# Expert loop: weight-remainder splits gathered on VectorE, gated activation done as one ScalarE function

A Trainium2 kernel in raw Bass, reviewed for correctness before it was run.

## The reference

~~~python
import numpy as np
import jax
import jax.numpy as jnp
def _softmax(x, axis=-1):
    return jax.nn.softmax(x, axis=axis)
def _gelu(x):
    return jax.nn.gelu(x, approximate=True)
def _silu(x):
    return jax.nn.silu(x)
def _sigmoid(x):
    return jax.nn.sigmoid(x)
def _layernorm(x, axis=-1, eps=1e-05):
    m = jnp.mean(x, axis=axis, keepdims=True)
    v = jnp.var(x, axis=axis, keepdims=True)
    return (x - m) / jnp.sqrt(v + eps)
def _scatter_add(tgt, idx, src, axis=0):
    return tgt.at[idx].add(src)
def _segment_sum(src, seg, n):
    return jax.ops.segment_sum(src, seg, n)
kernel_name = 'mk_gnn_ffn_d1_gnn_r8_d09e81'
def setup_inputs(seed: int=0):
    np.random.seed(seed)
    _w = jnp.asarray
    def _rec_inputs():
        import jax
        import jax.numpy as jnp
        _gk = jax.random.key(seed)
        x = -0.0005963 + 1.001 * jax.random.normal(jax.random.fold_in(_gk, 1), (384, 1024), jnp.float32)
        src = jax.random.randint(jax.random.fold_in(_gk, 2), (6144,), 0, 384, jnp.int32)
        dst = jnp.minimum((384 * jax.random.uniform(jax.random.fold_in(_gk, 3), (6144,)) ** 2.0).astype(jnp.int32), 3071)
        _o = jnp.argsort(dst, stable=True)
        src = src[_o]
        dst = dst[_o]
        edge_type_5 = jax.random.randint(jax.random.fold_in(_gk, 12), (6144,), 0, 5, jnp.int32)
        return (x, src, dst, edge_type_5)
    x, src, dst, edge_type_5 = _rec_inputs()
    def _L0_gnn_setup():
        import jax, jax.numpy as jnp
        import numpy as np
        N = 384
        E = 12288
        IN_F = 1024
        OUT_F = 1024
        H = 16
        D = OUT_F // H
        NUM_ETYPES = 4
        def _build_mask(edge_index, edge_type, edge_type_weights, dtype):
            src, dst = (edge_index[0], edge_index[1])
            w = jax.nn.softplus(edge_type_weights)
            mask = jnp.full((N, N), -jnp.inf, dtype=dtype)
            mask = mask.at[src, dst].set(w[edge_type - 1])
            diag = jnp.diagonal(mask)
            idx = jnp.arange(N)
            mask = mask.at[idx, idx].set(jnp.where(jnp.isneginf(diag), w[3], diag))
            return mask
        key = jax.random.key(seed)
        ks = jax.random.split(key, 20)
        p = lambda k, shape: jax.random.normal(k, shape, dtype=jnp.float32) * 0.02
        return {'x': jax.random.normal(ks[0], (N, IN_F), dtype=jnp.float32), 'edge_index': jax.random.randint(ks[1], (2, E), 0, N), 'edge_type': jax.random.randint(ks[2], (E,), 1, NUM_ETYPES + 1), 'edge_type_weights': jnp.ones((NUM_ETYPES,), jnp.float32) + 0.1 * jax.random.normal(ks[3], (NUM_ETYPES,), dtype=jnp.float32), 'wq': p(ks[4], (OUT_F, IN_F)), 'bq': p(ks[5], (OUT_F,)), 'wk': p(ks[6], (OUT_F, IN_F)), 'bk': p(ks[7], (OUT_F,)), 'wv': p(ks[8], (OUT_F, IN_F)), 'bv': p(ks[9], (OUT_F,)), 'wiq': p(ks[10], (OUT_F, OUT_F)), 'biq': p(ks[11], (OUT_F,)), 'wik': p(ks[12], (OUT_F, OUT_F)), 'bik': p(ks[13], (OUT_F,)), 'wiv': p(ks[14], (OUT_F, OUT_F)), 'biv': p(ks[15], (OUT_F,)), 'wo': p(ks[16], (OUT_F, OUT_F)), 'bo': p(ks[17], (OUT_F,))}
    _L0_gnn_all = _L0_gnn_setup()
    _L0_gnn_in = {k: v for k, v in _L0_gnn_all.items() if k in ('edge_type_weights', 'wq', 'bq', 'wk', 'bk', 'wv', 'bv', 'wiq', 'biq', 'wik', 'bik', 'wiv', 'biv', 'wo', 'bo')}
    del _L0_gnn_all
    def _L0_ffn_setup():
        import jax, jax.numpy as jnp
        import numpy as np
        D, H, E, K = (1024, 512, 8, 2)
        B, T = (2, 256)
        def _layernorm(x, g, b, eps=1e-05):
            mu = jnp.mean(x, axis=-1, keepdims=True)
            var = jnp.mean(jnp.square(x - mu), axis=-1, keepdims=True)
            return (x - mu) * jax.lax.rsqrt(var + eps) * g + b
        def _expert(x, g, b, W1, b1, W2, b2, Wo, bo):
            x = _layernorm(x, g, b)
            x1 = x @ W1 + b1
            x2 = jnp.clip(x @ W2 + b2, -20.0, 20.0)
            hidden = jnp.clip(x1 * (x2 * jax.nn.sigmoid(x2)), -10000.0, 10000.0)
            return jnp.clip(hidden @ Wo + bo, -10000.0, 10000.0)
        key = jax.random.key(seed)
        ks = jax.random.split(key, 6)
        s = 0.02
        return {'x': jax.random.normal(ks[0], (B, T, D), jnp.float32), 'ln_g': jnp.ones((D,), jnp.float32), 'ln_b': jnp.zeros((D,), jnp.float32), 'router_w': jax.random.normal(ks[1], (D, E), jnp.float32) * s, 'eg': jnp.ones((E, D), jnp.float32), 'eb': jnp.zeros((E, D), jnp.float32), 'W1': jax.random.normal(ks[2], (E, D, H), jnp.float32) * s, 'b1': jnp.zeros((E, H), jnp.float32), 'W2': jax.random.normal(ks[3], (E, D, H), jnp.float32) * s, 'b2': jnp.zeros((E, H), jnp.float32), 'Wo': jax.random.normal(ks[4], (E, H, D), jnp.float32) * s, 'bo': jnp.zeros((E, D), jnp.float32)}
    _L0_ffn_all = _L0_ffn_setup()
    _L0_ffn_in = {k: v for k, v in _L0_ffn_all.items() if k in ('ln_g', 'ln_b', 'router_w', 'eg', 'eb', 'W1', 'b1', 'W2', 'b2', 'Wo', 'bo')}
    del _L0_ffn_all
    return {'x': x, 'src': src, 'dst': dst, 'edge_type_5': edge_type_5, 'L0_gnn_edge_type_weights': _L0_gnn_in['edge_type_weights'], 'L0_gnn_wq': _L0_gnn_in['wq'], 'L0_gnn_bq': _L0_gnn_in['bq'], 'L0_gnn_wk': _L0_gnn_in['wk'], 'L0_gnn_bk': _L0_gnn_in['bk'], 'L0_gnn_wv': _L0_gnn_in['wv'], 'L0_gnn_bv': _L0_gnn_in['bv'], 'L0_gnn_wiq': _L0_gnn_in['wiq'], 'L0_gnn_biq': _L0_gnn_in['biq'], 'L0_gnn_wik': _L0_gnn_in['wik'], 'L0_gnn_bik': _L0_gnn_in['bik'], 'L0_gnn_wiv': _L0_gnn_in['wiv'], 'L0_gnn_biv': _L0_gnn_in['biv'], 'L0_gnn_wo': _L0_gnn_in['wo'], 'L0_gnn_bo': _L0_gnn_in['bo'], 'L0_ffn_ln_g': _L0_ffn_in['ln_g'], 'L0_ffn_ln_b': _L0_ffn_in['ln_b'], 'L0_ffn_router_w': _L0_ffn_in['router_w'], 'L0_ffn_eg': _L0_ffn_in['eg'], 'L0_ffn_eb': _L0_ffn_in['eb'], 'L0_ffn_W1': _L0_ffn_in['W1'], 'L0_ffn_b1': _L0_ffn_in['b1'], 'L0_ffn_W2': _L0_ffn_in['W2'], 'L0_ffn_b2': _L0_ffn_in['b2'], 'L0_ffn_Wo': _L0_ffn_in['Wo'], 'L0_ffn_bo': _L0_ffn_in['bo']}
def reference(x, src, dst, edge_type_5, L0_gnn_edge_type_weights, L0_gnn_wq, L0_gnn_bq, L0_gnn_wk, L0_gnn_bk, L0_gnn_wv, L0_gnn_bv, L0_gnn_wiq, L0_gnn_biq, L0_gnn_wik, L0_gnn_bik, L0_gnn_wiv, L0_gnn_biv, L0_gnn_wo, L0_gnn_bo, L0_ffn_ln_g, L0_ffn_ln_b, L0_ffn_router_w, L0_ffn_eg, L0_ffn_eb, L0_ffn_W1, L0_ffn_b1, L0_ffn_W2, L0_ffn_b2, L0_ffn_Wo, L0_ffn_bo):
    import jax
    import jax.numpy as jnp
    def _L0_gnn_ref(x, edge_index, edge_type, edge_type_weights, wq, bq, wk, bk, wv, bv, wiq, biq, wik, bik, wiv, biv, wo, bo):
        import jax, jax.numpy as jnp
        import numpy as np
        N = 384
        E = 12288
        IN_F = 1024
        OUT_F = 1024
        H = 16
        D = OUT_F // H
        NUM_ETYPES = 4
        def _build_mask(edge_index, edge_type, edge_type_weights, dtype):
            src, dst = (edge_index[0], edge_index[1])
            w = jax.nn.softplus(edge_type_weights)
            mask = jnp.full((N, N), -jnp.inf, dtype=dtype)
            mask = mask.at[src, dst].set(w[edge_type - 1])
            diag = jnp.diagonal(mask)
            idx = jnp.arange(N)
            mask = mask.at[idx, idx].set(jnp.where(jnp.isneginf(diag), w[3], diag))
            return mask
        q = x @ wq.T + bq
        k = x @ wk.T + bk
        v = x @ wv.T + bv
        q2 = (q @ wiq.T + biq).reshape(N, H, D).transpose(1, 0, 2)
        k2 = (k @ wik.T + bik).reshape(N, H, D).transpose(1, 0, 2)
        v2 = (v @ wiv.T + biv).reshape(N, H, D).transpose(1, 0, 2)
        mask = _build_mask(edge_index, edge_type, edge_type_weights, x.dtype)
        scale = 1.0 / np.sqrt(D).astype(np.float32)
        scores = jnp.einsum('hnd,hmd->hnm', q2, k2) * scale + mask[None]
        attn = jax.nn.softmax(scores, axis=-1)
        out = jnp.einsum('hnm,hmd->hnd', attn, v2)
        out = out.transpose(1, 0, 2).reshape(N, OUT_F)
        return out @ wo.T + bo
    def _L0_ffn_ref(x, ln_g, ln_b, router_w, eg, eb, W1, b1, W2, b2, Wo, bo):
        import jax, jax.numpy as jnp
        import numpy as np
        D, H, E, K = (1024, 512, 8, 2)
        B, T = (2, 256)
        def _layernorm(x, g, b, eps=1e-05):
            mu = jnp.mean(x, axis=-1, keepdims=True)
            var = jnp.mean(jnp.square(x - mu), axis=-1, keepdims=True)
            return (x - mu) * jax.lax.rsqrt(var + eps) * g + b
        def _expert(x, g, b, W1, b1, W2, b2, Wo, bo):
            x = _layernorm(x, g, b)
            x1 = x @ W1 + b1
            x2 = jnp.clip(x @ W2 + b2, -20.0, 20.0)
            hidden = jnp.clip(x1 * (x2 * jax.nn.sigmoid(x2)), -10000.0, 10000.0)
            return jnp.clip(hidden @ Wo + bo, -10000.0, 10000.0)
        Bb, Tt, Dd = x.shape
        xf = _layernorm(x.reshape(-1, Dd), ln_g, ln_b)
        N = xf.shape[0]
        logits = xf @ router_w
        scores, idx = jax.lax.top_k(logits, K)
        gate = jax.nn.softmax(scores, axis=-1)
        gates_e = jnp.zeros((N, E), xf.dtype).at[jnp.arange(N)[:, None], idx].add(gate)
        def body(acc, p):
            gcol, g, b, w1, bb1, w2, bb2, wo, bbo = p
            return (acc + gcol[:, None] * _expert(xf, g, b, w1, bb1, w2, bb2, wo, bbo), None)
        out, _ = jax.lax.scan(body, jnp.zeros_like(xf), (gates_e.T, eg, eb, W1, b1, W2, b2, Wo, bo))
        return out.reshape(Bb, Tt, Dd)
    edge_index = jnp.stack([src, dst])
    x = x + _L0_gnn_ref(_layernorm(x, axis=-1), edge_index, edge_type_5, L0_gnn_edge_type_weights, L0_gnn_wq, L0_gnn_bq, L0_gnn_wk, L0_gnn_bk, L0_gnn_wv, L0_gnn_bv, L0_gnn_wiq, L0_gnn_biq, L0_gnn_wik, L0_gnn_bik, L0_gnn_wiv, L0_gnn_biv, L0_gnn_wo, L0_gnn_bo)
    x = x + _L0_ffn_ref(_layernorm(x, axis=-1)[None], L0_ffn_ln_g, L0_ffn_ln_b, L0_ffn_router_w, L0_ffn_eg, L0_ffn_eb, L0_ffn_W1, L0_ffn_b1, L0_ffn_W2, L0_ffn_b2, L0_ffn_Wo, L0_ffn_bo)[0]
    return x
_drawn_inputs = setup_inputs
def setup_inputs(seed=0):
    import zlib
    import numpy as np
    out = dict(_drawn_inputs(seed))
    spreads = {'L0_ffn_ln_g': (1.0, 0.2),
     'L0_ffn_ln_b': (0.0, 0.1),
     'L0_ffn_eg': (1.0, 0.6),
     'L0_ffn_eb': (0.0, 0.702),
     'L0_ffn_b1': (0.0, 0.646),
     'L0_ffn_b2': (0.0, 0.625),
     'L0_ffn_bo': (0.0, 0.1)}
    factors = {'L0_gnn_edge_type_weights': 6.319,
     'L0_gnn_wq': 4.013,
     'L0_gnn_bq': 8.0,
     'L0_gnn_wk': 4.129,
     'L0_gnn_bk': 8.0,
     'L0_gnn_bv': 6.33,
     'L0_gnn_wiq': 4.087,
     'L0_gnn_biq': 8.0,
     'L0_gnn_wik': 4.203,
     'L0_gnn_bik': 8.0,
     'L0_gnn_biv': 3.586}
    for name, (base, spread) in spreads.items():
        noise = np.random.default_rng([zlib.crc32(name.encode()), seed]).standard_normal(out[name].shape)
        drawn = base * np.exp(spread * noise) if base else spread * noise
        out[name] = jnp.asarray(drawn.astype(out[name].dtype))
    for name, factor in factors.items():
        out[name] = (out[name] * factor).astype(out[name].dtype)
    return out
~~~

## The kernel before

This version passed the check below.

Parts that the change does not touch are left out, as marked.

~~~python
from contextlib import ExitStack, contextmanager
import numpy as np
import concourse.bass as bass
from concourse import mybir
from concourse.alu_op_type import AluOpType as ALU
F32 = mybir.dt.float32
F32R = mybir.dt.float32r
F16 = mybir.dt.float16
I32 = mybir.dt.int32
U32 = mybir.dt.uint32
ACT = mybir.ActivationFunctionType
AX = mybir.AxisListType.X
P = 128
N = 384
NT = N // P
D = 1024
KT = D // P
HEADS = 16
HD = D // HEADS
EDGES = 6144
EG = EDGES // P
NE = 8
HF = 512
HT = HF // P
EPS = 1e-5
NEG = -1e30
BIG = 3.0e38
CK = 4
CW = 512
CE = CK * CW
GNN_CHUNKS = 7 * 4
EXP_CHUNKS = 6
CAP = P
WARM_UP = 24
WIN = 2
PIECE = 12
def expert_order():
    order = []
    for e in range(NE + 1):
        if e < NE:
            order += [(e, 0), (e, 1), (e, 2), (e, 3)]
        if e > 0:
            order += [(e - 1, 4), (e - 1, 5)]
    return order
EXPERT_ORDER = expert_order()
LO_ON_POOL = (1, 4)
CHUNKS = GNN_CHUNKS + len(EXPERT_ORDER)
RAWS = 7
OUT_LAST = GNN_CHUNKS - 1
LNB_FREE = OUT_LAST + 8
XF_FREE = LNB_FREE + 1
UP_LAST = CHUNKS - 5
SLOT = [c % 3 for c in range(OUT_LAST)] + [4] + [(3, 0, 1, 2, 4)[j % 5] for j in range(len(EXPERT_ORDER))]
RAW = [c % 3 if c < OUT_LAST else (c - OUT_LAST) % 5 if c < LNB_FREE else (5, 6, 3, 4, 0, 1, 2)[(c - LNB_FREE) % RAWS] for c in range(CHUNKS)]
FIRST = GNN_CHUNKS + 5
LAST = (NE - 2, NE - 1)
POOL_LO = {c for c in range(FIRST, CHUNKS - 3) if (c - FIRST) % 6 in LO_ON_POOL} | {CHUNKS - 2}
def nth(c):
    return sum(1 for k in range(c + 1) if (k in POOL_LO) == (c in POOL_LO))
def before(c):
    return max((p + 1 for p in range(c) if SLOT[p] == SLOT[c]), default=0)
def raw_before(c):
    return max((p for p in range(c) if RAW[p] == RAW[c]), default=None)
def raw_loads(c):
    return sum(1 for p in range(c + 1) if RAW[p] == RAW[c])
def gnn_ffn(nc, x, src, dst, ety, srcb, dstb, ew, wg, bcols, bo, lng, lnb, rw, egc, ebc, wf, b1, b2, be, out):
    ctx = ExitStack()
    with ctx:
        def sem(name):
            return ctx.enter_context(nc.semaphore(name))
        def psum(name, shape, dt=F32):
            return ctx.enter_context(nc.psum_tensor(name, shape, dt))
        def sb(stack, name, shape, dt):
            return stack.enter_context(nc.sbuf_tensor(name, shape, dt))
        raw = sb(ctx, "raw", [P, 3, CE], F32)
        hi = [sb(ctx, f"hi{s}", [P, CE], F32R) for s in range(3)]
        lo = [sb(ctx, f"lo{s}", [P, CE], F32R) for s in range(3)]
        ident = sb(ctx, "ident", [P, P], F32)
        small = sb(ctx, "small", [P, 70], F32)
# ... lines 80 to 108 left out
        with ExitStack() as ffn:
# ... lines 110 to 133 left out
            with ExitStack() as router:
                xft = sb(router, "xft", [P, KT, P], F32)
            raws += [raw5[:, :], xfb[:, NT - 1:NT + 1, :].rearrange("p a d -> p (a d)")]
            hh = sb(ffn, "hh", [P, CW], F32)
            with ExitStack() as router2:
# ... lines 139 to 158 left out
            fr = sb(ffn, "fr", [P, NT, 8], F32)
        zbuf = nc.dram_tensor("z_rows", (N, D), F32, kind="Internal").ap()
        ybuf = nc.dram_tensor("y_rows", (LAST[0] * CAP, D), F32, kind="Internal").ap()
        mbuf = nc.dram_tensor("mask_rows", (N * N + WIN * P, 1), F32, kind="Internal").ap()
        mask_rows = mbuf[0:N * N, :].rearrange("(t p j) o -> p t (j o)", t=NT, p=P)
        ps = psum("ps", [P, 8, CW])
        B = [ps[:, i, :] for i in range(8)]
        raw_ready = [sem(f"raw_ready{s}") for s in range(RAWS)]
        hi_done, lo_done, chunk_used = sem("hi_done"), sem("lo_done"), sem("chunk_used")
        pool_lo_done = sem("pool_lo_done")
        x_in = [sem(f"x_in{t}") for t in range(NT)]
        edges_in, bias_in, keys_in = sem("edges_in"), sem("bias_in"), [sem("keys_in0"), sem("keys_in1")]
        consts_ready = sem("consts_ready")
        stats_ready, rstd_ready, pool_chain = sem("stats_ready"), sem("rstd_ready"), sem("pool_chain")
        normed, x_turned, x_hi, x_lo = sem("normed"), sem("x_turned"), sem("x_hi"), sem("x_lo")
        dve_chain, act_chain = sem("dve_chain"), sem("act_chain")
        bank_hi, group_evacuated = sem("bank_hi"), sem("group_evacuated")
        types_ready, base_filled, base_ready, base_stored = sem("types_ready"), sem("base_filled"), sem("base_ready"), sem("base_stored")
        places_ready, scattered, mask_in = sem("places_ready"), sem("scattered"), sem("mask_in")
# ... lines 178 to 182 left out
        proj_ready, resid_in = sem("proj_ready"), sem("resid_in")
        stored = sem("stored")
        ffn_in, rows_in, ffn_consts, rows_ready = sem("ffn_in"), sem("rows_in"), sem("ffn_consts"), sem("rows_ready")
        resid_ready, var_ready, xf_ready, fr_ready, z_ready = sem("resid_ready"), sem("var_ready"), sem("xf_ready"), sem("fr_ready"), sem("z_ready")
        xf_turned, xft_ready, logits_ready, z_stored = sem("xf_turned"), sem("xft_ready"), sem("logits_ready"), sem("z_stored")
        gap_ready, gates_ready, sel_ready, pos_ready = sem("gap_ready"), sem("gates_ready"), sem("sel_ready"), sem("pos_ready")
        slot_oh_ready, tok_summed, tok_ready, rows_u_ready = sem("slot_oh_ready"), sem("tok_summed"), sem("tok_ready"), sem("rows_u_ready")
        gathered, sel_set = [sem("gathered0"), sem("gathered1")], sem("sel_set")
        xg_turned, xg_scaled, xg_hi_done, xg_lo_done = sem("xg_turned"), sem("xg_scaled"), sem("xg_hi_done"), sem("xg_lo_done")
        x2_clipped, sig_done, h_ready, h_turned, ht_hi_done, ht_lo_done = (
            sem("x2_clipped"), sem("sig_done"), sem("h_ready"), sem("h_turned"), sem("ht_hi_done"), sem("ht_lo_done"))
        y_ready, y_stored = sem("y_ready"), [sem("y_stored0"), sem("y_stored1")]
        y_rows_in = [[sem(f"y_rows_in{j}_{t}") for t in range(NT)] for j in range(2)]
        last_oh, last_oh_turned, last_oh_ready = sem("last_oh"), sem("last_oh_turned"), sem("last_oh_ready")
        slot_gates, y_half, y_hi_done, y_lo_done = sem("slot_gates"), sem("y_half"), sem("y_hi_done"), sem("y_lo_done")
        rows_scaled, tile_added, last_summed, out_ready = sem("rows_scaled"), sem("tile_added"), sem("last_summed"), sem("out_ready")
        most_ready, over_raw, over_cols_in = sem("most_ready"), [sem(f"over_raw{s}") for s in range(3)], sem("over_cols_in")
        over_w_hi, over_w_lo, over_expert, over_z_in = sem("over_w_hi"), sem("over_w_lo"), sem("over_expert"), sem("over_z_in")
        over_sel, over_turned, over_hi, over_lo = sem("over_sel"), sem("over_turned"), sem("over_hi"), sem("over_lo")
        over_up, over_clipped, over_sig, over_h = sem("over_up"), sem("over_clipped"), sem("over_sig"), sem("over_h")
        over_scaled, over_h_turned, over_h_hi, over_h_lo, over_down, over_added = (
            sem("over_scaled"), sem("over_h_turned"), sem("over_h_hi"), sem("over_h_lo"), sem("over_down"), sem("over_added"))
        over_dve = sem("over_dve")
        def f0(e):
            return GNN_CHUNKS + 6 * e - 2
        def up_chunks(e):
            return f0(e) + (2 if e == 0 else 0)
        stat = small[:, 0:36].rearrange("p (t k) -> p t k", t=NT)
        mv = small[:, 36:42].rearrange("p (t k) -> p t k", t=NT)
# ... lines 212 to 217 left out
        HALVES = [(m, h) for m in range(6) for h in range(2)]
        NAMES = ["v1", "v2", "k1", "k2", "q1", "q2"]
        GATHERS = [(0, 0), (0, 1), (1, 0), (1, 1), (2, 0), (2, 1)]
        YG_SLOT = [0, 2, 4, 1, 3, 5]
        last_rows = raws[RAW[UP_LAST]][:, 0:2 * NT * P].rearrange("p (e t s) -> p e t s", e=2, t=NT)
        last_slots = hi[SLOT[UP_LAST]][:, D:D + 2 * NT * P].rearrange("p (e t s) -> p e t s", e=2, t=NT)
        y_hi = [hi[SLOT[c]][:, 0:D] for c in (UP_LAST, UP_LAST + 1)]
        y_lo = [lo[SLOT[c]][:, 0:D] for c in (UP_LAST, UP_LAST + 1)]
        slot_gate = r3[:, 7, 0:2]
        lg, eq, ranked, oh1, gates, oh2, pos, tmp, posm, over_gate = (r8[:, j, :, :] for j in range(10))
        SUM_BANKS = [(0, 1), (5, 6), (2, 7)]
        def banks(group):
            return B[0:4] if group % 2 == 0 else B[4:8]
        X_HALVES = [(half, t) for half in range(2) for t in range(NT)]
        def x_bank(t, half):
            return B[4 * half + t]
        def f32(ap):
            return ap.bitcast(F32)
        def wait_lo(engine, c):
            engine.wait_ge(pool_lo_done if c in POOL_LO else lo_done, nth(c))
        @contextmanager
        def crowded(engine, at_end=None):
            engine.wait_ge(most_ready, 1)
            tokens = engine.value_load(most[0:1, 0:1])
            with engine.If(tokens > CAP):
                with engine.Fori(0, NE) as e:
                    yield e
                if at_end is not None:
                    engine.wait_ge(*at_end)
        block = ctx.enter_context(nc.Block())
        @block.sync
        def _(sp):
# ... lines 250 to 252 left out
            def load(c):
                if raw_before(c) is not None:
                    wait_lo(sp, raw_before(c))
                srcw = wg[c] if c < GNN_CHUNKS else wf[EXPERT_ORDER[c - GNN_CHUNKS][0], EXPERT_ORDER[c - GNN_CHUNKS][1]]
                sp.dma_start(raws[RAW[c]], srcw).then_inc(raw_ready[RAW[c]], 16)
            for c in range(GNN_CHUNKS + 2):
                load(c)
# ... lines 260 to 292 left out
            with crowded(sp, at_end=(over_added, NE * (NT - 1))) as e:
                sp.wait_ge(over_expert, e + 1)
                sp.wait_ge(over_sel, e + 1)
                for j in range(EXP_CHUNKS):
                    if j >= 3:
                        sp.wait_ge(over_w_lo, e * EXP_CHUNKS + (j - 2))
                    sp.dma_start(raws[j % 3], wf[bass.ds(e, 1), j].rearrange("o p c -> (o p) c")).then_inc(over_raw[j % 3], 16)
                for j, a in enumerate((egc, ebc)):
                    sp.dma_start(over_cols[:, j, :], a[:, bass.ds(e, 1), :].rearrange("p o k -> p (o k)")).then_inc(over_cols_in, 16)
# ... lines 302 to 311 left out
        def _(pool):
# ... lines 313 to 335 left out
            for g in range(EG):
                pool.wait_ge(places_ready, g // PIECE + 1)
                if g and g % WIN == 0:
                    pool.wait_ge(scattered, 16 * g)
                pool.indirect_dma_start(out=mbuf[:, :], out_offset=bass.IndirectOffsetOnAxis(ap=bits[:, 1, g:g + 1], axis=0),
                                        in_=colf[:, 5, g:g + 1], in_offset=None).then_inc(scattered, 16)
            pool.wait_ge(scattered, 16 * EG)
            pool.dma_start(mask8[:, :, :], mask_rows).then_inc(mask_in, 16)
            for h in range(HEADS):
                pool.wait_ge(first_inverse, h + 1)
                pool.tensor_scalar(pr[:, h % 2, 0, :], pr[:, h % 2, 0, :], rinv[:, h % 2, 0:1], None,
                                   ALU.mult).then_inc(first_normalised, 1)
            pool.wait_ge(o_ready, HEADS)
# ... lines 349 to 363 left out
            pool.iota(r8[:, 11, :, :], pattern=[[0, NT], [CAP, NE]], base=0, channel_multiplier=0,
                      allow_small_or_imprecise_dtypes=True).then_inc(ffn_consts, 1)
            pool.wait_ge(resid_in, 16 * 6)
            for t in range(NT):
                pool.tensor_tensor(xres[:, t, :], xres[:, t, :], bob, ALU.add).then_inc(resid_ready, 1)
            for t in range(NT):
                for n in range(2):
                    pool.wait_ge(var_ready, 2 * t + n + 1)
                    pool.tensor_tensor(fr[:, t, 4 + 2 * n:5 + 2 * n], fr[:, t, n:n + 1], halfneg, ALU.pow).then_inc(fr_ready, 1)
            def split_lo(c):
                pool.wait_ge(hi_done, c + 1)
                pool.tensor_tensor(lo[SLOT[c]][:, :], raws[RAW[c]], f32(hi[SLOT[c]][:, :]), ALU.subtract).then_inc(pool_lo_done, 1)
            def gather_rows(n):
                t, j = GATHERS[n]
                pool.indirect_dma_start(out=yg[:, YG_SLOT[n], :], out_offset=None, in_=ybuf[:, :],
                                        in_offset=bass.IndirectOffsetOnAxis(ap=rows_u[:, j, t:t + 1], axis=0)).then_inc(y_rows_in[j][t], 16)
            def gather_tokens(e, par):
                pool.indirect_dma_start(out=xg[:, par, :], out_offset=None, in_=zbuf[:, :],
                                        in_offset=bass.IndirectOffsetOnAxis(ap=slot_tok[:, e:e + 1], axis=0)).then_inc(gathered[par], 16)
            def select(e, slot):
                pool.tensor_copy(selx[:, slot, :], sels[:, e:e + 1].to_broadcast([48, P])).then_inc(sel_set, 1)
# ... lines 385 to 392 left out
            for e in range(NE):
                if e < NE - 2:
                    pool.wait_ge(xg_lo_done, 2 * e + 2)
                    gather_tokens(e + 2, e % 2)
                if e == NE - 1:
                    pool.wait_ge(rows_u_ready, 1)
                    pool.wait_ge(y_stored[0], 16 * 3)
                    pool.wait_ge(y_stored[1], 16 * 3)
                    for n in range(3):
                        gather_rows(n)
                for c in range(f0(e) + 3, min(f0(e) + 9, CHUNKS)):
                    if c in POOL_LO:
                        split_lo(c)
                if e == NE - 1:
                    pool.wait_ge(chunk_used, up_chunks(e) + 4)
                    for n in range(3, 6):
                        gather_rows(n)
                    for n in (4, 5):
                        t, j = GATHERS[n]
                        pool.wait_ge(rows_scaled, n - 3)
                        ins = pool.tensor_tensor(xres[:, t, :], xres[:, t, :], yg[:, YG_SLOT[n], :], ALU.add)
                        if n == 4:
                            link(ins)
                    ins.then_inc(tile_added, 1)
                if 1 <= e < NE - 2:
                    pool.wait_ge(chunk_used, f0(e) + 5)
                    select(e + 2, (e + 2) % 3)
        @block.scalar
        def _(act):
# ... lines 422 to 430 left out
            def split_hi(c):
                act.wait_ge(raw_ready[RAW[c]], 16 * raw_loads(c))
                if before(c):
                    act.wait_ge(chunk_used, before(c))
                act.activation(hi[SLOT[c]][:, :], raws[RAW[c]], ACT.Copy).then_inc(hi_done, 1)
            chain = [0]
            def link(ins):
# ... lines 438 to 500 left out
            act.wait_ge(gap_ready, 1)
            act.activation(r3[:, 8, :], r3[:, 7, :], ACT.Sigmoid)
            act.activation(r3[:, 9, :], r3[:, 7, :], ACT.Sigmoid, scale=-1.0).then_inc(gates_ready, 1)
            def scale_tokens(e, par):
                for a in range(2):
                    act.wait_ge(xg_turned, 2 * e + a + 1)
                    for k in range(4 * a, 4 * a + 4):
                        ins = act.activation(xg[:, par, k * P:(k + 1) * P], B[5 + a][:, (k % 4) * P:(k % 4 + 1) * P],
                                             ACT.Identity, scale=egb[:, 0, e, k:k + 1], bias=egb[:, 1, e, k:k + 1])
                    ins.then_inc(xg_scaled, 1)
                    act.wait_ge(xg_scaled, 2 * e + a + 1)
                    act.activation(xg_hi[:, par, 4 * a:4 * a + 4, :].rearrange("p k n -> p (k n)"), xg[:, par, a * CW:(a + 1) * CW],
                                   ACT.Copy).then_inc(xg_hi_done, 1)
            def sigmoid(e):
                act.wait_ge(x2_clipped, e + 1)
                act.activation(sg[:, :], x2c[:, :], ACT.Sigmoid).then_inc(sig_done, 1)
            def turned_hi(e, par):
                act.wait_ge(h_turned, e + 1)
                act.activation(ht_hi[:, par, :, :].rearrange("p k n -> p (k n)"), B[2], ACT.Copy).then_inc(ht_hi_done, 1)
            scale_tokens(0, 0)
            for e in range(NE):
                nxt = [k if FIRST <= k < CHUNKS else None for k in range(f0(e) + 3, f0(e) + 9)]
                if e:
                    turned_hi(e - 1, (e - 1) % 2)
                for k in nxt[0:3]:
                    if k:
                        split_hi(k)
                sigmoid(e)
                if e + 1 < NE:
                    scale_tokens(e + 1, (e + 1) % 2)
                for k in nxt[3:6]:
                    if k:
                        split_hi(k)
            turned_hi(NE - 1, (NE - 1) % 2)
            act.wait_ge(last_oh_turned, 1)
            act.wait_ge(chunk_used, UP_LAST + 1)
            for j in range(2):
# ... lines 538 to 551 left out
            with crowded(act) as e:
                act.wait_ge(over_expert, e + 1)
                for j in range(EXP_CHUNKS):
                    act.wait_ge(over_raw[j % 3], e * 32 + 16 * (j // 3 + 1))
                    act.activation(hi[j][:, :], raws[j % 3], ACT.Copy).then_inc(over_w_hi, 1)
                act.wait_ge(over_cols_in, e * 32 + 32)
                for t in range(1, NT):
                    step = e * (NT - 1) + t
                    act.wait_ge(over_turned, step)
                    for k in range(KT):
                        ins = act.activation(xg[:, 0, k * P:(k + 1) * P], B[5 + k // 4][:, (k % 4) * P:(k % 4 + 1) * P],
                                             ACT.Identity, scale=over_cols[:, 0, k:k + 1], bias=over_cols[:, 1, k:k + 1])
                    ins.then_inc(over_scaled, 1)
                    act.wait_ge(over_scaled, step)
                    act.activation(xg_hi[:, 0, :, :].rearrange("p k n -> p (k n)"), xg[:, 0, :], ACT.Copy).then_inc(over_hi, 1)
                    act.wait_ge(over_clipped, step)
                    act.activation(sg[:, :], x2c[:, :], ACT.Sigmoid).then_inc(over_sig, 1)
                    act.wait_ge(over_h_turned, step)
                    act.activation(ht_hi[:, 0, :, :].rearrange("p k n -> p (k n)"), B[2], ACT.Copy).then_inc(over_h_hi, 1)
        @block.vector
        def _(dve):
            chain = [0]
            def link(ins):
                chain[0] += 1
                ins.then_inc(dve_chain, 1)
                dve.wait_ge(dve_chain, chain[0])
            def split_lo(c):
                dve.wait_ge(hi_done, c + 1)
                dve.tensor_tensor(lo[SLOT[c]][:, :], raws[RAW[c]], f32(hi[SLOT[c]][:, :]), ALU.subtract).then_inc(lo_done, 1)
            def x_stats(t):
                dve.wait_ge(x_in[t], 16)
# ... lines 583 to 585 left out
            def x_norm(t):
                dve.wait_ge(rstd_ready, t + 1)
                dve.tensor_scalar(xin[:, t, :], xin[:, t, :], mv[:, t, 0:1], rs[:, 3 + t:4 + t], ALU.subtract, ALU.mult).then_inc(normed, 1)
            def x_rest(n):
                half, t = X_HALVES[n]
                dve.wait_ge(x_hi, n + 1)
                cut = (slice(None), slice(CK * half, CK * (half + 1)), slice(t * P, (t + 1) * P))
                dve.tensor_tensor(xt_lo[cut], x_bank(t, half).rearrange("p (k n) -> p k n", k=CK),
                                  f32(xt_hi[cut]), ALU.subtract).then_inc(x_lo, 1)
            x_stats(0)
            x_stats(1)
# ... lines 597 to 599 left out
            x_norm(2)
            split_lo(0)
            for n in range(2 * NT):
                x_rest(n)
# ... lines 604 to 692 left out
            for h in range(HEADS + 2):
                if h + 1 < HEADS:
                    maxima(h + 1)
                if h >= 2:
                    o, rows = h - 2, slice(HD * (h % 2), HD * (h % 2) + HD)
                    dve.wait_ge(o_hi_done, o + 1)
                    dve.scalar_tensor_tensor(out=t_lo[rows, o // 2, :], in0=B[6 + h % 2][rows, 0:N],
                                             scalar=gbias[rows, 1, o // 2:o // 2 + 1], in1=f32(t_hi[rows, o // 2, :]),
                                             op0=ALU.add, op1=ALU.subtract).then_inc(o_lo_done, 1)
                if h == 3:
                    split_lo(OUT_LAST - 1)
                if h < HEADS:
                    for j in range(NT):
# ... lines 706 to 708 left out
                        dve.tensor_tensor(at_lo[:, h % 2, j, :], B[3 + j][:, 0:N], f32(at_hi[:, h % 2, j, :]),
                                          ALU.subtract).then_inc(at_lo_done, 1)
                if h + 1 < HEADS:
                    normalise(h + 1)
# ... lines 713 to 715 left out
            link(dve.tensor_copy(brow[:, :], brow_f[:, :]))
            dve.tensor_tensor(brow[32:48, :], brow_f[32:48, :], f32(brow[32:48, :]), ALU.subtract).then_inc(rows_ready, 1)
            dve.wait_ge(rows_ready, 1)
            dve.wait_ge(resid_ready, NT)
# ... lines 720 to 724 left out
            for t in range(NT):
# ... lines 726 to 743 left out
                both_stats(xf[:, t, :], xstat[:, t, :, :], fmv[:, t, 2:4])
                dve.tensor_scalar(fr[:, t, 1:2], fmv[:, t, 3:4], EPS, None, ALU.add).then_inc(var_ready, 1)
                if t > 0:
                    split_lo(GNN_CHUNKS + t)
                dve.wait_ge(fr_ready, 2 * t + 2)
                dve.wait_ge(xf_turned, 2 * t + 2)
                dve.tensor_scalar(xf[:, t, :], xf[:, t, :], fmv[:, t, 2:3], fr[:, t, 6:7], ALU.subtract, ALU.mult).then_inc(z_ready, 1)
            order, first_row = r8[:, 10, :, :], r8[:, 11, :, :]
            m1, m2, mx = r3[:, 0, :], r3[:, 1, :], r3[:, 2, :]
# ... lines 753 to 766 left out
            dve.tensor_tensor(sel16[:, :, :], oh1, oh2, ALU.add).then_inc(sel_ready, 1)
            dve.tensor_tensor(r3[:, 7, :], m1, m2, ALU.subtract).then_inc(gap_ready, 1)
            dve.wait_ge(sel_ready, 1)
            link(dve.tensor_scalar(tmp, sel16[:, :, :], -1024.0, 1024.0, ALU.mult, ALU.add))
# ... lines 771 to 781 left out
            for j, oh in enumerate((oh1, oh2)):
# ... lines 783 to 786 left out
                link(dve.scalar_tensor_tensor(out=r3[:, 3 + j, :], in0=r3[:, 5, :], scalar=float(CAP - 1),
                                              in1=r3[:, 6, :], op0=ALU.min, op1=ALU.add))
            dve.tensor_copy(rows_u[:, :, :], r3[:, 3:5, :]).then_inc(rows_u_ready, 1)
            dve.wait_ge(gates_ready, 1)
# ... lines 791 to 802 left out
            def tokens_lo(e, par):
                for a in range(2):
                    half = slice(4 * a, 4 * a + 4)
                    dve.wait_ge(xg_hi_done, 2 * e + a + 1)
                    dve.tensor_tensor(xg_lo[:, par, half, :].rearrange("p k n -> p (k n)"), xg[:, par, a * CW:(a + 1) * CW],
                                      f32(xg_hi[:, par, half, :]).rearrange("p k n -> p (k n)"), ALU.subtract).then_inc(xg_lo_done, 1)
            def hidden_lo(e, par):
                dve.wait_ge(ht_hi_done, e + 1)
                dve.tensor_tensor(ht_lo[:, par, :, :].rearrange("p k n -> p (k n)"), B[2],
                                  f32(ht_hi[:, par, :, :]).rearrange("p k n -> p (k n)"), ALU.subtract).then_inc(ht_lo_done, 1)
            def store_y(e, par):
                dve.wait_ge(chunk_used, f0(e + 1) + 6 if e < NE - 1 else CHUNKS)
                if e >= 2:
                    dve.wait_ge(y_stored[par], 16 * (e // 2))
                dve.tensor_scalar(y[:, par, :].rearrange("p (a n) -> p a n", a=2), ps[:, 3:5, :], 10000.0, -10000.0,
                                  ALU.min, ALU.max).then_inc(y_ready, 1)
            tokens_lo(0, 0)
            split_lo(FIRST - 2)
            split_lo(FIRST - 1)
            for e in range(NE):
                nxt = [k if FIRST <= k < CHUNKS and k not in POOL_LO else None for k in range(f0(e) + 3, f0(e) + 9)]
                if e:
                    hidden_lo(e - 1, (e - 1) % 2)
                if e >= 2:
                    store_y(e - 2, e % 2)
                if nxt[0]:
                    split_lo(nxt[0])
                if e == NE - 1:
                    wait_lo(dve, UP_LAST)
                    for j in range(2):
                        for t in range(NT):
                            ins = dve.tensor_scalar(last_rows[:, j, t, :], slots16[:, :], posm[:, t, LAST[j]:LAST[j] + 1], None, ALU.is_equal)
                    ins.then_inc(last_oh, 1)
                if nxt[1]:
                    split_lo(nxt[1])
                dve.wait_ge(chunk_used, up_chunks(e) + 2)
                if e:
                    dve.wait_ge(h_ready, e)
                dve.tensor_scalar(x2c[:, :], B[1], 20.0, -20.0, ALU.min, ALU.max).then_inc(x2_clipped, 1)
                if nxt[2]:
                    split_lo(nxt[2])
                dve.wait_ge(sig_done, e + 1)
                link(dve.tensor_tensor(sg[:, :], x2c[:, :], sg[:, :], ALU.mult))
                if e + 1 < NE:
                    tokens_lo(e + 1, (e + 1) % 2)
                dve.wait_ge(chunk_used, up_chunks(e) + 4)
                if e:
                    dve.wait_ge(h_turned, e)
                link(dve.tensor_tensor(hh[:, :], B[0], sg[:, :], ALU.mult))
                dve.tensor_scalar(hh[:, :], hh[:, :], 10000.0, -10000.0, ALU.min, ALU.max).then_inc(h_ready, 1)
                for k in nxt[3:6]:
                    if k:
                        split_lo(k)
            def add_rows(n):
                t, j = GATHERS[n]
                dve.wait_ge(y_rows_in[j][t], 16)
                link(dve.scalar_tensor_tensor(out=xres[:, t, :], in0=yg[:, YG_SLOT[n], :], scalar=r3[:, 8 + j, t:t + 1],
                                              in1=xres[:, t, :], op0=ALU.mult, op1=ALU.add))
            def y_rest(e, cut):
                dve.scalar_tensor_tensor(out=y_lo[e][:, cut], in0=y[:, e, cut], scalar=slot_gate[:, e:e + 1], in1=f32(y_hi[e][:, cut]),
                                         op0=ALU.mult, op1=ALU.subtract).then_inc(y_lo_done, 1)
            hidden_lo(NE - 1, (NE - 1) % 2)
            store_y(NE - 2, (NE - 2) % 2)
# ... lines 866 to 871 left out
            add_rows(3)
            dve.wait_ge(chunk_used, CHUNKS)
            halves = [slice(0, CW), slice(CW, D)]
            for half in range(2):
                dve.tensor_scalar(y[:, 1, halves[half]], B[3 + half], 10000.0, -10000.0, ALU.min, ALU.max).then_inc(y_half, 1)
            for half in range(2):
                dve.wait_ge(y_hi_done, 2 + half)
# ... lines 879 to 887 left out
            with crowded(dve) as e:
# ... lines 889 to 891 left out
                for j in range(EXP_CHUNKS):
                    dve.wait_ge(over_w_hi, e * EXP_CHUNKS + (j + 1))
                    dve.tensor_tensor(lo[j][:, :], raws[j % 3], f32(hi[j][:, :]), ALU.subtract).then_inc(over_w_lo, 1)
                for t in range(1, NT):
                    step = e * (NT - 1) + t
                    dve.wait_ge(over_hi, step)
                    dve.tensor_tensor(xg_lo[:, 0, :, :].rearrange("p k n -> p (k n)"), xg[:, 0, :],
                                      f32(xg_hi[:, 0, :, :]).rearrange("p k n -> p (k n)"), ALU.subtract).then_inc(over_lo, 1)
                    dve.wait_ge(over_up, step)
                    dve.tensor_scalar(x2c[:, :], B[1], 20.0, -20.0, ALU.min, ALU.max).then_inc(over_clipped, 1)
                    dve.wait_ge(over_sig, step)
                    dve.tensor_tensor(sg[:, :], x2c[:, :], sg[:, :], ALU.mult).then_inc(over_dve, 1)
                    dve.wait_ge(over_dve, e * (3 * (NT - 1)) + (3 * t - 2))
                    dve.tensor_tensor(hh[:, :], B[0], sg[:, :], ALU.mult).then_inc(over_dve, 1)
                    dve.wait_ge(over_dve, e * (3 * (NT - 1)) + (3 * t - 1))
                    dve.tensor_scalar(hh[:, :], hh[:, :], 10000.0, -10000.0, ALU.min, ALU.max).then_inc(over_h, 1)
                    dve.wait_ge(over_h_hi, step)
                    dve.tensor_tensor(ht_lo[:, 0, :, :].rearrange("p k n -> p (k n)"), B[2],
                                      f32(ht_hi[:, 0, :, :]).rearrange("p k n -> p (k n)"), ALU.subtract).then_inc(over_h_lo, 1)
                    dve.wait_ge(over_down, step)
                    dve.tensor_scalar(y[:, 0, :].rearrange("p (a n) -> p a n", a=2), ps[:, 3:5, :], 10000.0, -10000.0,
                                      ALU.min, ALU.max).then_inc(over_dve, 1)
                    dve.wait_ge(over_dve, e * (3 * (NT - 1)) + 3 * t)
                    dve.scalar_tensor_tensor(out=xres[:, t, :], in0=y[:, 0, :], scalar=fr[:, t, 7:8],
                                             in1=xres[:, t, :], op0=ALU.mult, op1=ALU.add).then_inc(over_added, 1)
                    dve.wait_ge(over_added, step)
        @block.tensor
        def _(pe):
            def three(o, a, b, first, last):
                for n, (s, m) in enumerate(((0, 0), (0, 1), (1, 0))):
                    ins = pe.matmul(o, a[s], b[m], start=first and n == 0, stop=last and n == 2)
                return ins
            def keep_warm(bank, times):
                for _ in range(times):
# ... lines 926 to 933 left out
            def weight(c, k, cut=slice(0, CW)):
                w = slice(k * CW + cut.start, k * CW + cut.stop)
                return hi[SLOT[c]][:, w], lo[SLOT[c]][:, w]
            def half(i):
                m, h = HALVES[i]
# ... lines 939 to 941 left out
                for part in range(2):
# ... lines 943 to 946 left out
                    if NAMES[m][1] == "2":
                        pe.wait_ge(group_evacuated, 2 * (m - 1) + part + 1)
                    act_hi, act_lo = (t_hi, t_lo) if NAMES[m][1] == "2" else (xt_hi, xt_lo)
                    for kk in range(CK):
                        k = CK * part + kk
# ... lines 952 to 1063 left out
            def down(e, par, c):
                pe.wait_ge(ht_lo_done, e + 1)
                if e:
                    pe.wait_ge(y_ready, e)
# ... lines 1068 to 1075 left out
            def turn_hidden(e):
                pe.wait_ge(h_ready, e + 1)
                if e:
                    pe.wait_ge(ht_lo_done, e)
                for k in range(HT):
                    ins = pe.transpose(B[2][:, k * P:(k + 1) * P], hh[:, k * P:(k + 1) * P], ident[:, :])
                ins.then_inc(h_turned, 1)
            turn_tokens(0, 0)
            pe.wait_ge(rows_ready, 1)
            for e in range(NE):
# ... lines 1086 to 1088 left out
                if e:
                    pe.wait_ge(x2_clipped, e)
                up(B[1], e, par, c, slice(CW, 2 * CW))
                if e + 1 < NE:
                    turn_tokens(e + 1, 1 - par)
                if e:
                    pe.wait_ge(h_ready, e)
                up(B[0], e, par, c + 2, slice(0, CW))
                if e:
# ... lines 1098 to 1132 left out
            with crowded(pe) as e:
                pe.wait_ge(over_sel, e + 1)
                pe.wait_ge(over_w_lo, e * EXP_CHUNKS + EXP_CHUNKS)
                for t in range(1, NT):
# ... lines 1137 to 1142 left out
                    ins.then_inc(over_turned, 1)
                    pe.wait_ge(over_lo, step)
                    over_sum(B[1], xg_hi, xg_lo, KT, 0, slice(CW, 2 * CW))
                    over_sum(B[0], xg_hi, xg_lo, KT, 2, slice(0, CW)).then_inc(over_up, 1)
                    pe.wait_ge(over_h, step)
                    for k in range(HT):
                        ins = pe.transpose(B[2][:, k * P:(k + 1) * P], hh[:, k * P:(k + 1) * P], ident[:, :])
                    ins.then_inc(over_h_turned, 1)
                    pe.wait_ge(over_h_lo, step)
                    over_sum(B[3], ht_hi, ht_lo, HT, 4, slice(D, D + CW))
                    over_sum(B[4], ht_hi, ht_lo, HT, 5, slice(D + CW, 2 * D)).then_inc(over_down, 1)
                pe.wait_ge(over_added, e * (NT - 1) + (NT - 1))
                pe.sem_inc(over_expert, 1)
_INS = ["x", "src", "dst", "ety", "srcb", "dstb", "ew", "wg", "bcols", "bo", "lng", "lnb", "rw", "egc", "ebc", "wf", "b1", "b2", "be"]
# ... lines 1157 to 1178 left out
def kernel(**inputs):
# ... lines 1180 to 1183 left out
    args = [nc.dram_tensor(f"in_{n}", arrays[n].shape, mybir.dt.from_np(arrays[n].dtype), kind="ExternalInput").ap() for n in _INS]
    out = nc.dram_tensor("out_0", (N, D), F32, kind="ExternalOutput").ap()
# ... lines 1186 to 1189 left out
~~~

## The change

Every weight chunk's low half is now computed by VectorE, so one counter, `lo_done`, tells all engines how far the chunks have come and in the expert loop GpSimd keeps only the gathers, selects and final adds. The sigmoid followed by a VectorE multiply becomes a single `ACT.Silu` on the clipped gate. This saves one VectorE instruction and one dependency per expert. The freed wait is filled by moving one weight split ahead of the product that forms `hh`, and the overflow path gets the same activation with renumbered counts.

~~~diff
--- before.py
+++ after.py
@@ -42,9 +42,8 @@
         if e > 0:
             order += [(e - 1, 4), (e - 1, 5)]
     return order
 EXPERT_ORDER = expert_order()
-LO_ON_POOL = (1, 4)
 CHUNKS = GNN_CHUNKS + len(EXPERT_ORDER)
 RAWS = 7
 OUT_LAST = GNN_CHUNKS - 1
 LNB_FREE = OUT_LAST + 8
@@ -53,11 +52,8 @@
 SLOT = [c % 3 for c in range(OUT_LAST)] + [4] + [(3, 0, 1, 2, 4)[j % 5] for j in range(len(EXPERT_ORDER))]
 RAW = [c % 3 if c < OUT_LAST else (c - OUT_LAST) % 5 if c < LNB_FREE else (5, 6, 3, 4, 0, 1, 2)[(c - LNB_FREE) % RAWS] for c in range(CHUNKS)]
 FIRST = GNN_CHUNKS + 5
 LAST = (NE - 2, NE - 1)
-POOL_LO = {c for c in range(FIRST, CHUNKS - 3) if (c - FIRST) % 6 in LO_ON_POOL} | {CHUNKS - 2}
-def nth(c):
-    return sum(1 for k in range(c + 1) if (k in POOL_LO) == (c in POOL_LO))
 def before(c):
     return max((p + 1 for p in range(c) if SLOT[p] == SLOT[c]), default=0)
 def raw_before(c):
     return max((p for p in range(c) if RAW[p] == RAW[c]), default=None)
@@ -164,9 +160,8 @@
         ps = psum("ps", [P, 8, CW])
         B = [ps[:, i, :] for i in range(8)]
         raw_ready = [sem(f"raw_ready{s}") for s in range(RAWS)]
         hi_done, lo_done, chunk_used = sem("hi_done"), sem("lo_done"), sem("chunk_used")
-        pool_lo_done = sem("pool_lo_done")
         x_in = [sem(f"x_in{t}") for t in range(NT)]
         edges_in, bias_in, keys_in = sem("edges_in"), sem("bias_in"), [sem("keys_in0"), sem("keys_in1")]
         consts_ready = sem("consts_ready")
         stats_ready, rstd_ready, pool_chain = sem("stats_ready"), sem("rstd_ready"), sem("pool_chain")
@@ -188,19 +183,19 @@
         gap_ready, gates_ready, sel_ready, pos_ready = sem("gap_ready"), sem("gates_ready"), sem("sel_ready"), sem("pos_ready")
         slot_oh_ready, tok_summed, tok_ready, rows_u_ready = sem("slot_oh_ready"), sem("tok_summed"), sem("tok_ready"), sem("rows_u_ready")
         gathered, sel_set = [sem("gathered0"), sem("gathered1")], sem("sel_set")
         xg_turned, xg_scaled, xg_hi_done, xg_lo_done = sem("xg_turned"), sem("xg_scaled"), sem("xg_hi_done"), sem("xg_lo_done")
-        x2_clipped, sig_done, h_ready, h_turned, ht_hi_done, ht_lo_done = (
-            sem("x2_clipped"), sem("sig_done"), sem("h_ready"), sem("h_turned"), sem("ht_hi_done"), sem("ht_lo_done"))
+        x2_clipped, silu_done, h_ready, h_turned, ht_hi_done, ht_lo_done = (
+            sem("x2_clipped"), sem("silu_done"), sem("h_ready"), sem("h_turned"), sem("ht_hi_done"), sem("ht_lo_done"))
         y_ready, y_stored = sem("y_ready"), [sem("y_stored0"), sem("y_stored1")]
         y_rows_in = [[sem(f"y_rows_in{j}_{t}") for t in range(NT)] for j in range(2)]
         last_oh, last_oh_turned, last_oh_ready = sem("last_oh"), sem("last_oh_turned"), sem("last_oh_ready")
         slot_gates, y_half, y_hi_done, y_lo_done = sem("slot_gates"), sem("y_half"), sem("y_hi_done"), sem("y_lo_done")
         rows_scaled, tile_added, last_summed, out_ready = sem("rows_scaled"), sem("tile_added"), sem("last_summed"), sem("out_ready")
         most_ready, over_raw, over_cols_in = sem("most_ready"), [sem(f"over_raw{s}") for s in range(3)], sem("over_cols_in")
         over_w_hi, over_w_lo, over_expert, over_z_in = sem("over_w_hi"), sem("over_w_lo"), sem("over_expert"), sem("over_z_in")
         over_sel, over_turned, over_hi, over_lo = sem("over_sel"), sem("over_turned"), sem("over_hi"), sem("over_lo")
-        over_up, over_clipped, over_sig, over_h = sem("over_up"), sem("over_clipped"), sem("over_sig"), sem("over_h")
+        over_up, over_clipped, over_silu, over_h = sem("over_up"), sem("over_clipped"), sem("over_silu"), sem("over_h")
         over_scaled, over_h_turned, over_h_hi, over_h_lo, over_down, over_added = (
             sem("over_scaled"), sem("over_h_turned"), sem("over_h_hi"), sem("over_h_lo"), sem("over_down"), sem("over_added"))
         over_dve = sem("over_dve")
         def f0(e):
@@ -233,9 +228,9 @@
             return B[4 * half + t]
         def f32(ap):
             return ap.bitcast(F32)
         def wait_lo(engine, c):
-            engine.wait_ge(pool_lo_done if c in POOL_LO else lo_done, nth(c))
+            engine.wait_ge(lo_done, c + 1)
         @contextmanager
         def crowded(engine, at_end=None):
             engine.wait_ge(most_ready, 1)
             tokens = engine.value_load(most[0:1, 0:1])
@@ -369,11 +364,8 @@
             for t in range(NT):
                 for n in range(2):
                     pool.wait_ge(var_ready, 2 * t + n + 1)
                     pool.tensor_tensor(fr[:, t, 4 + 2 * n:5 + 2 * n], fr[:, t, n:n + 1], halfneg, ALU.pow).then_inc(fr_ready, 1)
-            def split_lo(c):
-                pool.wait_ge(hi_done, c + 1)
-                pool.tensor_tensor(lo[SLOT[c]][:, :], raws[RAW[c]], f32(hi[SLOT[c]][:, :]), ALU.subtract).then_inc(pool_lo_done, 1)
             def gather_rows(n):
                 t, j = GATHERS[n]
                 pool.indirect_dma_start(out=yg[:, YG_SLOT[n], :], out_offset=None, in_=ybuf[:, :],
                                         in_offset=bass.IndirectOffsetOnAxis(ap=rows_u[:, j, t:t + 1], axis=0)).then_inc(y_rows_in[j][t], 16)
@@ -399,11 +391,8 @@
                     pool.wait_ge(y_stored[0], 16 * 3)
                     pool.wait_ge(y_stored[1], 16 * 3)
                     for n in range(3):
                         gather_rows(n)
-                for c in range(f0(e) + 3, min(f0(e) + 9, CHUNKS)):
-                    if c in POOL_LO:
-                        split_lo(c)
                 if e == NE - 1:
                     pool.wait_ge(chunk_used, up_chunks(e) + 4)
                     for n in range(3, 6):
                         gather_rows(n)
@@ -510,11 +499,11 @@
                     ins.then_inc(xg_scaled, 1)
                     act.wait_ge(xg_scaled, 2 * e + a + 1)
                     act.activation(xg_hi[:, par, 4 * a:4 * a + 4, :].rearrange("p k n -> p (k n)"), xg[:, par, a * CW:(a + 1) * CW],
                                    ACT.Copy).then_inc(xg_hi_done, 1)
-            def sigmoid(e):
+            def silu(e):
                 act.wait_ge(x2_clipped, e + 1)
-                act.activation(sg[:, :], x2c[:, :], ACT.Sigmoid).then_inc(sig_done, 1)
+                act.activation(sg[:, :], x2c[:, :], ACT.Silu).then_inc(silu_done, 1)
             def turned_hi(e, par):
                 act.wait_ge(h_turned, e + 1)
                 act.activation(ht_hi[:, par, :, :].rearrange("p k n -> p (k n)"), B[2], ACT.Copy).then_inc(ht_hi_done, 1)
             scale_tokens(0, 0)
@@ -524,9 +513,9 @@
                     turned_hi(e - 1, (e - 1) % 2)
                 for k in nxt[0:3]:
                     if k:
                         split_hi(k)
-                sigmoid(e)
+                silu(e)
                 if e + 1 < NE:
                     scale_tokens(e + 1, (e + 1) % 2)
                 for k in nxt[3:6]:
                     if k:
@@ -564,9 +553,9 @@
                     ins.then_inc(over_scaled, 1)
                     act.wait_ge(over_scaled, step)
                     act.activation(xg_hi[:, 0, :, :].rearrange("p k n -> p (k n)"), xg[:, 0, :], ACT.Copy).then_inc(over_hi, 1)
                     act.wait_ge(over_clipped, step)
-                    act.activation(sg[:, :], x2c[:, :], ACT.Sigmoid).then_inc(over_sig, 1)
+                    act.activation(sg[:, :], x2c[:, :], ACT.Silu).then_inc(over_silu, 1)
                     act.wait_ge(over_h_turned, step)
                     act.activation(ht_hi[:, 0, :, :].rearrange("p k n -> p (k n)"), B[2], ACT.Copy).then_inc(over_h_hi, 1)
         @block.vector
         def _(dve):
@@ -819,9 +808,9 @@
             tokens_lo(0, 0)
             split_lo(FIRST - 2)
             split_lo(FIRST - 1)
             for e in range(NE):
-                nxt = [k if FIRST <= k < CHUNKS and k not in POOL_LO else None for k in range(f0(e) + 3, f0(e) + 9)]
+                nxt = [k if FIRST <= k < CHUNKS else None for k in range(f0(e) + 3, f0(e) + 9)]
                 if e:
                     hidden_lo(e - 1, (e - 1) % 2)
                 if e >= 2:
                     store_y(e - 2, e % 2)
@@ -840,18 +829,19 @@
                     dve.wait_ge(h_ready, e)
                 dve.tensor_scalar(x2c[:, :], B[1], 20.0, -20.0, ALU.min, ALU.max).then_inc(x2_clipped, 1)
                 if nxt[2]:
                     split_lo(nxt[2])
-                dve.wait_ge(sig_done, e + 1)
-                link(dve.tensor_tensor(sg[:, :], x2c[:, :], sg[:, :], ALU.mult))
                 if e + 1 < NE:
                     tokens_lo(e + 1, (e + 1) % 2)
+                if nxt[3]:
+                    split_lo(nxt[3])
+                dve.wait_ge(silu_done, e + 1)
                 dve.wait_ge(chunk_used, up_chunks(e) + 4)
                 if e:
                     dve.wait_ge(h_turned, e)
                 link(dve.tensor_tensor(hh[:, :], B[0], sg[:, :], ALU.mult))
                 dve.tensor_scalar(hh[:, :], hh[:, :], 10000.0, -10000.0, ALU.min, ALU.max).then_inc(h_ready, 1)
-                for k in nxt[3:6]:
+                for k in nxt[4:6]:
                     if k:
                         split_lo(k)
             def add_rows(n):
                 t, j = GATHERS[n]
@@ -898,21 +888,19 @@
                     dve.tensor_tensor(xg_lo[:, 0, :, :].rearrange("p k n -> p (k n)"), xg[:, 0, :],
                                       f32(xg_hi[:, 0, :, :]).rearrange("p k n -> p (k n)"), ALU.subtract).then_inc(over_lo, 1)
                     dve.wait_ge(over_up, step)
                     dve.tensor_scalar(x2c[:, :], B[1], 20.0, -20.0, ALU.min, ALU.max).then_inc(over_clipped, 1)
-                    dve.wait_ge(over_sig, step)
-                    dve.tensor_tensor(sg[:, :], x2c[:, :], sg[:, :], ALU.mult).then_inc(over_dve, 1)
-                    dve.wait_ge(over_dve, e * (3 * (NT - 1)) + (3 * t - 2))
+                    dve.wait_ge(over_silu, step)
                     dve.tensor_tensor(hh[:, :], B[0], sg[:, :], ALU.mult).then_inc(over_dve, 1)
-                    dve.wait_ge(over_dve, e * (3 * (NT - 1)) + (3 * t - 1))
+                    dve.wait_ge(over_dve, e * (2 * (NT - 1)) + (2 * t - 1))
                     dve.tensor_scalar(hh[:, :], hh[:, :], 10000.0, -10000.0, ALU.min, ALU.max).then_inc(over_h, 1)
                     dve.wait_ge(over_h_hi, step)
                     dve.tensor_tensor(ht_lo[:, 0, :, :].rearrange("p k n -> p (k n)"), B[2],
                                       f32(ht_hi[:, 0, :, :]).rearrange("p k n -> p (k n)"), ALU.subtract).then_inc(over_h_lo, 1)
                     dve.wait_ge(over_down, step)
                     dve.tensor_scalar(y[:, 0, :].rearrange("p (a n) -> p a n", a=2), ps[:, 3:5, :], 10000.0, -10000.0,
                                       ALU.min, ALU.max).then_inc(over_dve, 1)
-                    dve.wait_ge(over_dve, e * (3 * (NT - 1)) + 3 * t)
+                    dve.wait_ge(over_dve, e * (2 * (NT - 1)) + 2 * t)
                     dve.scalar_tensor_tensor(out=xres[:, t, :], in0=y[:, 0, :], scalar=fr[:, t, 7:8],
                                              in1=xres[:, t, :], op0=ALU.mult, op1=ALU.add).then_inc(over_added, 1)
                     dve.wait_ge(over_added, step)
         @block.tensor
~~~

## The check

The check is the build for the chip, then a run in the instruction-level simulator with its race detector on. The run must end, and the outputs must be finite and agree with the reference within bounds. The ways it can end:

A. it passes
B. a data race: two accesses to the same memory (SBUF, PSUM or DRAM) that nothing orders, a PSUM bank conflict among them
C. a semaphore race: a wait that different increments can meet, or an increment or clear that is not ordered with a wait and can change what the wait sees
D. deadlock or hang: instructions wait on each other for ever, whether the build finds the cycle, the simulator stops, or the run times out
E. NaN or inf turns up in an output or on the way
F. wrong values: finite, but they differ from the reference by more than the check allows
G. a read of memory that was never written or still holds another tile's data, or an access out of bounds
H. the build refuses the kernel: no space, an operand or instruction that the hardware rules do not allow, or a check of the builder such as low-precision accumulation
I. the chip stops the program with an error

## The review, before the run

**`lo_done` against `wait_lo` (highest risk).** `wait_lo` is now `engine.wait_ge(lo_done, c + 1)`, which is right only if VectorE splits every chunk once and in order.
- `f0(e) = 26 + 6e`, so `nxt` covers 29+6e to 34+6e. `FIRST` is 33 and `CHUNKS` is 76.
- Before the loop, the visible calls reach 29 and 30 in the tile loop, then 31 and 32.
- Trip 0 yields only `nxt[4:6]`, which is 33 and 34. Trip 1 yields 35 to 40. Trip 7 yields 71 to 75, since 76 is dropped.
- Within a trip the calls run `nxt[0]`, `[1]`, `[2]`, `[3]`, then `nxt[4:6]`. None is skipped or repeated, so the total is 76 and VectorE is the only incrementer.
- `wait_lo(dve, UP_LAST)` needs 72, reached by `split_lo(71)` just above it.

**Deadlock from the earlier `split_lo(nxt[3])`.** This is the place that deserves the least trust.
- Chunk 32+6e shares its slot with chunk 27+6e, so ScalarE waits for `chunk_used >= 28+6e`. For e ≥ 1 that equals `up_chunks(e) + 2`, which VectorE already awaited before clipping `x2c`. For e = 0 the entry is None.
- ScalarE issues that `split_hi` after `silu(e)` and `scale_tokens(e+1)`. These need `x2_clipped` and the token transposes, which TensorE does right after `up(B[1], ...)`. Neither needs `h_ready` of this trip.
- The raw load needs the low half of chunk 25+6e, which is `nxt[2]` of the previous trip, or for e = 1 chunk 31, split before the loop.
- `nxt[2]` (31+6e) needs chunk 26+6e used, the first chunk of the same `up`.
- `nxt[4]` and `nxt[5]` need chunks 28+6e and 29+6e used. They stay behind `wait_ge(chunk_used, up_chunks(e) + 4)`.
- On trip 7, `nxt[3]` is 74 and needs chunk 69 used, a count of 70, which is `up_chunks(7) + 2`. No cycle.

**Buffers `hi`, `lo`, `raw`.** The write of `lo` for chunk c follows TensorE's use of chunk c−5 through `chunk_used`, ScalarE and `hi_done`. A raw slot is reloaded only after `wait_lo` on its former chunk, and that split followed the ScalarE read. `last_rows` lies in the raw slot of chunk 71, whose readers are both done by then.

**`x2c` and `sg`.** ScalarE writes `sg` after `x2_clipped`. VectorE reads it after `silu_done >= e + 1`. The product into `hh` is linked, so its read of `sg` finishes before the next clip lets ScalarE write again. The next write of `x2c` follows the previous `silu_done` wait. `hh` still waits for `h_turned`.

**GpSimd without splits.** `gather_tokens` still waits for `xg_lo_done >= 2e+2`. The final gathers wait for `y_stored` and for `chunk_used >= 72`. `select` waits for `f0(e) + 5 = 31+6e`, stronger than what the old split implied (30+6e). The removed instructions supplied no ordering these need in the shown code. The aliasing of `yg` is not shown, but its slot order and waits fit the two halves of the token buffers.

**Overflow path.** `over_dve` rises twice per step, four times per expert. The waits `4e + 2t − 1` and `4e + 2t` match for t = 1, 2. The reuse of `sg` and `x2c` is ordered by `over_clipped` and `over_silu`.

**Numerics.** Silu of the clipped value is `x2 * sigmoid(x2)`, exactly the reference. Later clips are unchanged. The Trainium skill's "ScalarE: Activation LUTs" lists `Silu` as an available function, says cheap functions such as copy and identity sit in every table set, and says a needed table load is inserted. Residual doubt: simulator support for or precision of `Silu`, and unseen lines that might still name a removed helper.

Chances: A 83%, B 4%, C 1%, D 4%, E 1%, F 3%, G 1%, H 2%, I 1%.

Forecast: A.

## The result

The version passed the check. It also gave the right result on a Trainium2 chip.

## Why

**One counter, in order.** The change rests on `engine.wait_ge(lo_done, c + 1)`, which is right only if VectorE splits every chunk once and in ascending order.

`f0(e)` is 26 + 6e, so `nxt` in trip e covers chunks 29+6e to 34+6e. Trip 0 keeps 33 and 34, because `FIRST` is 33. Trip 1 splits 35 to 40. Trip 7 splits 71 to 75. The calls stand in the order `nxt[0]`, `nxt[1]`, `nxt[2]`, `nxt[3]`, then `for k in nxt[4:6]:`.

Had the tail loop stayed `nxt[3:6]`, chunk 38 would have been split twice in trip 1. `lo_done` would then run one ahead, and `wait_lo(sp, raw_before(c))` could let a load overwrite a raw buffer that VectorE was still reading. Had one chunk stayed off VectorE's list, the count would never have reached 76. Neither slip was run.

**The split moved ahead of the product.** In VectorE's order, `split_lo(nxt[3])` now stands before the wait for `silu_done`, and so before this trip's `h_ready`. It needs the high half of chunk 32+6e.

ScalarE makes that half after `silu(e)` and `scale_tokens(e + 1, ...)`, once `chunk_used` has reached 28+6e. For e ≥ 1 that is `up_chunks(e) + 2`, which VectorE awaited before its clip. In trip 0 this entry is None.

`silu(e)` itself waits only for the clip, which VectorE issues earlier. The token scaling needs `turn_tokens(e + 1, 1 - par)`, which TensorE issues right after `up(B[1], ...)`. Nothing visible on this path needs the later `h_ready` of the same trip. Placing the split before the clip's `x2_clipped` would have closed a cycle: ScalarE's split stands after `silu(e)`, which waits for that clip.

**`x2c` and `sg`.** ScalarE reads `x2c` after `x2_clipped`. VectorE awaits `silu_done` before it can reach the next trip's clip, so the read is over before the buffer is written again.

`link(dve.tensor_tensor(hh[:, :], B[0], sg[:, :], ALU.mult))` waits for the product itself. This protects `sg` from the next `silu`, which needs a later clip. It also orders the in-place clip of `hh` after the product. Without the link that clip could read `hh` stale, since consecutive VectorE instructions are not ordered for a read after a write.

**GpSimd without splits.** `select` still waits for `f0(e) + 5`, which is 31+6e. The old split of chunk 34+6e implied only 30+6e. The late gathers still wait for `up_chunks(e) + 4`, which is 72 in trip 7. The removed instructions therefore supplied no stronger use of the weights as an ordering here.

**Overflow counts.** `over_dve` now rises twice per tile and four times per expert. The waits `4e + 2t - 1` and `4e + 2t` match for t = 1 and 2. Keeping the old factor of six for the expert would have asked for 7 in the second expert's first tile, where only 5 had arrived. That slip was not run.

**Numerics.** The clip comes before `ACT.Silu`, so the result stands for `x2 * sigmoid(x2)` of the clipped value, as in the reference. A second multiply by `x2c` would have been wrong, and it is gone from both paths.

**What is not settled.** The result does not say whether any expert exceeded `CAP` tokens, so the overflow branch may never have executed. No time was given, so any gain is unknown. The lines left out, among them parts of the loads and of TensorE's waits, are covered only by the pass and the chip run.

## On a chip

The Trainium skill's "ScalarE: Activation LUTs" says tables are fitted to error budgets and are not fp32-exact. This version did give the right result on a Trainium2 chip, which shows the table is close enough for these inputs but says nothing of an overflow branch they may not reach.

## The review in hindsight

The forecast was right. The deciding step was counting `nxt` trip by trip: "None is skipped or repeated, so the total is 76 and VectorE is the only incrementer." That closed the merge of two counters into one; the earlier splits stand partly in lines left out, but no chunk below 34 was on GpSimd before, so their counts did not change.

The second deciding step was following the moved split through ScalarE's program order and finding that "Neither needs `h_ready` of this trip." That closed the deadlock suspicion.

The remaining doubt about `Silu` support and precision was fairly kept small, and the simulator and chip runs removed it for these inputs. One real gap: the overflow counts were checked by arithmetic, but the review did not say that the branch runs only under `tokens > CAP`, so a pass might not exercise it.

## What to carry to other kernels

When two completion counters are merged into one, list every increment in program order over all trips, and check that each item occurs once, in ascending order and on one engine. When an instruction is moved ahead of a wait, follow what it needs through the other engines' program order and confirm that none of it lies behind a signal the moving engine gives only later. When a step is removed, recount every wait that used its increments, including in branches that run only on some inputs.
